# A change to a kernel

A Trainium2 kernel in raw Bass. Each change is traced through the code before it is run; then its result is given, and at the end why.

## The inputs

The reference program's inputs, by name, type and shape:

~~~text
L0_attn_x: float32 [4, 1024, 128]
L0_attn_qkv_w: float32 [384, 128]
L0_attn_temperature: float32 [16, 1, 1]
L0_attn_proj_w: float32 [128, 128]
L0_attn_proj_b: float32 [128]
L0_ffn_weight_q: int8 [128, 128]
L0_ffn_weight_scale: float32 [128]
L0_ffn_bias: float32 [128]
L1_attn_Wq: float32 [128, 128]
L1_attn_Wk: float32 [128, 128]
L1_attn_Wv: float32 [128, 128]
L1_attn_q_gamma: float32 [8]
L1_attn_q_beta: float32 [8]
L1_attn_k_gamma: float32 [8]
L1_attn_k_beta: float32 [8]
L1_attn_Wo: float32 [128, 128]
L1_attn_bo: float32 [128]
L1_ffn_w_gate: int32 [384, 128]
L1_ffn_w_up: int32 [384, 128]
L1_ffn_w_down: int32 [128, 384]
~~~

## The kernel

This version passes the check below. Parts that the changes do not touch are left out, as marked.

~~~python
from contextlib import ExitStack
import numpy as np
import concourse.bass as bass
from concourse import mybir
ALU = mybir.AluOpType
ACT = mybir.ActivationFunctionType
AX = mybir.AxisListType
F32 = mybir.dt.float32
F32R = mybir.dt.float32r
BF16 = mybir.dt.bfloat16
I32 = mybir.dt.int32
I8 = mybir.dt.int8
P = 128
B, S, C = 4, 1024, 128
H, D = 16, 8
GH = 4
GB = H // GH
HR = P // GH
SR = HR // 2
HALF = 512
NH2 = S // HALF
KT = S // P
TC = HALF // P
NCH = B * S // HALF
HID = 384
NJ = HID // P
PARTS = 2
PRODUCTS = PARTS * PARTS
SLOTS = 3
PS = 8
KB = 4
VB = 4
BK = HALF // 32
ACC, SIDE = 6, 7
LN_EPS = 1e-5
MAGIC = float(3 << 22)
RSQRT_SEED = 0x5F1FFFF9
RSQRT_STEP = 0.703952253
BOUND = 60.0
MARGIN = 1.01
NR = GH * TC
CHUNKS = [(0, 0), (0, 1), (0, 2), (0, 3), (1, 0), (0, 4), (1, 1), (0, 5),
          (1, 2), (0, 6), (1, 3), (0, 7), (1, 4), (1, 5), (1, 6), (1, 7)]
PASSES = [(layer, c // NH2, c % NH2, g) for layer, c in CHUNKS for g in range(GB)]
NP = len(PASSES)
def keys_of(layer, qh):
    return HALF * (qh + 1) if layer else S
# ... lines 48 to 62 left out
        tiles, at = [], 0
# ... lines 64 to 69 left out
STEPS = []
# ... lines 71 to 73 left out
NS = len(STEPS)
HOLDS = [[s for s in range(NS) if p_ in [x[0] for x in STEPS[s][1]]] for p_ in range(NP)]
FIRST, LAST_STEP = [x[0] for x in HOLDS], [x[-1] for x in HOLDS]
STEPS = [(*x, FIRST[x[0]] == s, LAST_STEP[x[0]] == s) for s, x in enumerate(STEPS)]
MASKED = [2 * sum(x[3] for x in STEPS[:s + 1]) for s in range(NS)]
def passes_of(layer, c):
    return [p for p, (l, b, qh, g) in enumerate(PASSES) if (l, b * NH2 + qh) == (layer, c)]
def first_slot(p):
    return (2 * FIRST[p] - 3) // 2 if p else 0
LN_UNITS = [("dve", n, 0) for n in ("ln_stats", "ln_aggr", "ln_rs1", "ln_rs2", "ln_out")]
QKT = [("pe", "qkT", 1), ("pe", "qkT", 0)]
PREP = [("pe", "qkv", t) for t in range(TC)] + \
       [("dve", n, 0) for n in ("square", "norms", "rs1", "rs2", "scale")] + QKT
MID = LN_UNITS + \
# ... lines 88 to 92 left out
LAST = LN_UNITS + [("pe", "normT", 0)] + \
# ... lines 94 to 96 left out
CONSTS = [("dve", "weights", 0), ("dve", "centre", 0), ("dve", "rot", 0), ("dve", "rot", 1)]
UNITS = {"prep": PREP, "mid": MID, "last": LAST, "consts": CONSTS}
def lane(name, c):
    return "mid" if (name, c) == ("last", NCH - 2) else name
def norm_number(name, c):
    return c + 1 if name == "mid" or c < NCH - 2 else NCH + 1 if c == NCH - 2 else NCH - 1
TANH_AT = 2
def ends_pair(s):
    return STEPS[s][5] and STEPS[s][0] % 2 == 1
PE_US = {"qkT": 0.6, "normT": 0.6, "qkv": 0.9, "proj": 1.15, "xqT": 0.4, "ffn": 0.4, "gate": 0.7, "up": 0.7, "down": 0.95}
READ_US = {"qkT": 1.5, "normT": 0.65, "qkv": 0.6, "proj": 0.75, "xqT": 0.45, "ffn": 1.2, "gate": 0.75, "up": 1.5, "down": 0.35}
DVE_US = {"ln_stats": 0.9, "ln_aggr": 0.8, "ln_out": 1.2, "ln_out_x": 1.2, "ln_out_y": 1.2, "amax": 1.2, "quant": 1.0,
# ... lines 109 to 111 left out
SMALL_OPS = {"ln_rs1": 4, "ln_rs2": 4, "rs1": 5, "rs2": 4}
def read_us(name, what):
    return 1.5 if (name, what) == ("last", "normT") else READ_US[what]
def dve_us(what, s):
    if what in SMALL_OPS:
        return SMALL_OPS[what] * (0.36 if STEPS[min(s, NS - 1)][3] else 0.21)
    return DVE_US[what]
def act_time(s):
    return 2 * (0.12 + 2 * STEPS[s][2] * 0.00077)
FIRST_KEYS = [("prep", 1, "pe", "qkT", 1), ("prep", 1, "dve", "scale_q", 0), ("prep", 1, "pe", "qkT", 0)]
BRANCHED = 7
# ... lines 123 to 125 left out
        after = first_slot(passes_of(0, c // NH2 * NH2 - NH2 - 1)[-1]) + 3 if c >= 2 * NH2 else BRANCHED
        jobs.append(dict(name="prep", c=c, after=after, due=first_slot(passes_of(0, c // NH2 * NH2)[0]) - 4))
    for c in range(NCH):
        after = LAST_STEP[passes_of(0, c)[-1]] + 4
        jobs.append(dict(name="mid", c=c, after=after, due=min(first_slot(passes_of(1, c)[0]) - 4, after + 28)))
    for c in range(NCH - 1):
        after = LAST_STEP[passes_of(1, c)[-1]] + 4
# ... lines 133 to 135 left out
        j.update(n=0, ready=0.0)
# ... lines 137 to 142 left out
    def slots_left(j):
        return sum(REST if e == "pe" else 0.6 for e, what, k in UNITS[j["name"]][j["n"]:])
# ... lines 145 to 165 left out
        def fits(j, by):
            name, c = j["name"], j["c"]
            e, what, k = UNITS[name][j["n"]]
            if e != "pe" or max(j["ready"], bank, j.get(k, 0.0) - 0.7 if what == "up" else 0.0) > by:
                return False
            if lane(name, c) == "mid" and name == "last" and what in ("normT", "gate", "up"):
                used = "down" if what == "up" else "up"
                if any(x["name"] == "last" and x["c"] < c and used in [u[1] for u in UNITS["last"][x["n"]:]] for x in jobs):
                    return False
            return True
# ... lines 176 to 239 left out
SLACK, LATE, OVER, TURN_BY, END, FREE, AHEAD, GAIN, REST = 0.2, 1.5, 1.6, 1.6, 60, 3, 0.0, -0.2, 1.0
SIDE_ORDER, JOBS, FRONT, BETWEEN = side_order()
LEFT = [(j["name"], j["c"], *u) for j in JOBS for u in j["left"]]
LEFT_DOWN = [x[4] for x in LEFT if x[2] == "pe"]
LEFT = [x for x in LEFT if x[2] != "pe"]
LEFT_FIRST = max(len(LEFT) - 3, 0)
assert all(x[:3] == ("last", NCH - 2, "dve") for x in LEFT) and (not LEFT or LEFT[-1][3] == "ln_out_y"), LEFT
assert LEFT_DOWN == list(range(TC - len(LEFT_DOWN), TC)), LEFT_DOWN
def number_fills():
    out, n = {}, 0
    for name, c, e, what, k in [x for items in SIDE_ORDER for x in items]:
        if e == "pe":
            out[name, c, what, k] = n
            n += 1
    return out
FILL = number_fills()
def slot_of(name, c, what, k):
    for s, items in enumerate(SIDE_ORDER):
        for x in items:
            if (x[0], x[1], x[3], x[4]) == (name, c, what, k):
                return s
    assert (name, c) in (("prep", 0), ("prep", 1), ("last", NCH - 1)) or (name, c, "dve", what, k) in LEFT or what == "down", (name, c, what, k)
    return -1 if name == "prep" else NS + 1
def check_order():
    for p, (layer, b, qh, g) in enumerate(PASSES):
        job = ("prep", "mid")[layer]
        if p >= GB:
            for c in range(b * NH2, b * NH2 + (NH2 if layer == 0 else qh + 1)):
                assert slot_of(job, c, "qkT", 0) < first_slot(p) - 1, (p, c)
        for c in range((b + 2) * NH2, min((b + 3) * NH2, NCH)):
            assert slot_of(job, c, "qkv", TC - 1) > LAST_STEP[p - VB] + 4 if p >= VB else True, (p, c)
    outs = [slot_of("last", c, "ln_out_y", 1) for c in range(NCH)]
    assert outs == sorted(outs), outs
check_order()
class Chain:
    def __init__(self, eng, sem):
        self.eng, self.sem, self.n = eng, sem, 0
    def step(self, ins):
        self.n += 1
        ins.then_inc(self.sem, 1)
        return self.n
    def need(self):
        self.eng.wait_ge(self.sem, self.n)
    def link(self, ins):
        self.step(ins)
        self.need()
def bc(ap, shape):
    return ap.to_broadcast(shape)
def rsqrt_first(v, ch, y, x, t):
    ch.link(v.tensor_scalar(y.bitcast(I32), x.bitcast(I32), -0.5, float(RSQRT_SEED), ALU.mult, ALU.add))
    ch.link(v.scalar_tensor_tensor(out=t, in0=y, scalar=-RSQRT_STEP, in1=y, op0=ALU.mult, op1=ALU.mult))
    ch.link(v.tensor_tensor(t, t, x, ALU.mult))
    ch.link(v.scalar_tensor_tensor(out=y, in0=t, scalar=RSQRT_STEP * 2.38924456, in1=y, op0=ALU.add, op1=ALU.mult))
def rsqrt_second(v, ch, y, x, t):
    root = 0.375 ** 0.5
    ch.link(v.scalar_tensor_tensor(out=t, in0=y, scalar=root, in1=y, op0=ALU.mult, op1=ALU.mult))
    ch.link(v.tensor_tensor(t, t, x, ALU.mult))
    ch.link(v.scalar_tensor_tensor(out=t, in0=t, scalar=-1.25 / root, in1=t, op0=ALU.add, op1=ALU.mult))
    ch.link(v.scalar_tensor_tensor(out=y, in0=t, scalar=1.875, in1=y, op0=ALU.add, op1=ALU.mult))
def program(nc, a, ctx):
    sb = lambda n, s, d: ctx.enter_context(nc.sbuf_tensor(n, s, d))
    sem = lambda n: ctx.enter_context(nc.semaphore(n))
    parts_dram = nc.dram_tensor("parts_scratch", (2, 2, B, GB * P, S), F32, kind="Internal").ap()
    shift_dram = nc.dram_tensor("shift_scratch", (GH * PARTS, HALF), F32, kind="Internal").ap()
    x_all = sb("x_all", [P, NCH, TC, C], F32)
# ... lines 305 to 308 left out
    w_out = sb("w_out", [P, 2, C], F32)
# ... lines 310 to 312 left out
    w_down = sb("w_down", [P, HID], F32)
# ... lines 314 to 319 left out
    ident = sb("ident", [P, P], F32)
# ... lines 321 to 328 left out
    attn = sb("attn", [P, HALF], F32)
# ... lines 330 to 339 left out
    warm = sb("warm", [P, HALF], BF16)
# ... lines 341 to 347 left out
    tok = {}
    for name in ("mid", "last"):
        y12 = sb(f"{name}_y12", [P, 2, TC, C], F32)
        tok[name] = {
            "st": sb(f"{name}_tok", [P, 7, 2 * TC], F32), "bn": sb(f"{name}_bn", [P, TC, 6], F32),
            "y1": y12[:, 0], "y2": y12[:, 1], "both": y12,
        }
# ... lines 355 to 360 left out
    yo = sb("yo", [P, TC, C], F32)
    xq = sb("xq", [P, TC, C], BF16)
    xqT = sb("xqT", [P, HALF], BF16)
    hT = sb("hT", [P, NJ, HALF], F32)
# ... lines 365 to 367 left out
    ps = ctx.enter_context(nc.psum_tensor("ps", [P, 8, HALF], F32))
# ... lines 369 to 371 left out
    def slot(k):
        q = k % SLOTS
        return ps[:, 2 * q:2 * q + 2, :]
# ... lines 375 to 389 left out
    head_turned, end_filled, h_ready, end_down = sem("head_turned"), sem("end_filled"), sem("h_ready"), sem("end_down")
    end_attn, end_proj, end_norm, end_turned = sem("end_attn"), sem("end_proj"), sem("end_norm"), sem("end_turned")
    end_high, end_low = sem("end_high"), sem("end_low")
    end_shift, end_norm_act, out_act = sem("end_shift"), sem("end_norm_act"), sem("out_act")
# ... lines 394 to 402 left out
    xq_ready = sem("xq_ready")
    bias_added = sem("bias_added")
    attn_ready, norm_ready = sem("attn_ready"), {n: sem(f"{n}_norm") for n in tok}
    gate_copied, tanh_ready, out_ready, y_out = sem("gate_copied"), sem("tanh_ready"), sem("out_ready"), sem("y_out")
    row_scores, row_read, shift_made = sem("row_scores"), sem("row_read"), sem("shift_made")
    shiftT_ps, shift_copied, shift_own = sem("shiftT_ps"), sem("shift_copied"), sem("shift_own")
    shift_out, shift_in = sem("shift_out"), sem("shift_in")
    POOL_CONSTS = 11
    WARM = (10, 4, 0, 22, 7)
    NLATE = 9
    layer_job = ("prep", "mid")
    buffers = lambda name, c: job["mid" if (name, c) == ("prep", 1) else name]
    PAIR = 2 * P
    pair = lambda h: slice(h * PAIR, (h + 1) * PAIR)
    tiles = lambda h: slice(2 * h, 2 * h + 2)
    PROJ_BANK, TURN_BANK, DOWN_BANKS = (2, 3), (4, 5), ((ACC, SIDE), (0, 1))
    HOLD = (9, 22 - 4 * len(LEFT_DOWN), 2, 6, 6)
    th_of = lambda j: th[:, 0, :] if j == 0 else th_end[j - 1]
    tiles_of = lambda c: slice((c % NH2) * TC, (c % NH2 + 1) * TC)
    def chunks_needed(layer, b, qh):
        return b * NH2 + (NH2 if layer == 0 else qh + 1)
    def first_rows(eng, p, u, dst, y):
        part = job["prep"]["part"][p * HR:(p + 1) * HR, u, y % PARTS if u else y // PARTS, :]
        eng.dma_start(dst[y:P:PRODUCTS, p, 0:HALF].bitcast(F32), part.bitcast(F32)).then_inc(rows_in[p], 16)
    def parts_sent(eng, name, u, n):
        pools = (name, u) == ("prep", 1) and n > 1
        eng.wait_ge(parts_out[name][u], 16 * PARTS * (n - pools))
        if pools:
            eng.wait_ge(second_k_out, 16 * PARTS)
    def send_parts(eng, name, c, u):
        eng.wait_ge(parts_ready[name], c * 2 + (2 - u))
        view = parts_dram[layer_job.index(name), u, c // NH2].rearrange("(r y) s -> r y s", y=PRODUCTS)
        for p in range(PARTS):
            y = slice(p, PRODUCTS, PARTS) if u else slice(p * PARTS, (p + 1) * PARTS)
            eng.dma_start(view[:, y, (c % NH2) * HALF:(c % NH2 + 1) * HALF],
                         bc(buffers(name, c)["part"][:, u, p, :].bitcast(F32).unsqueeze(1), [P, PARTS, HALF])
                         ).then_inc(second_k_out if (name, c, u) == ("prep", 1, 1) else parts_out[name][u], 16)
    block = ctx.enter_context(nc.Block())
    @block.sync
    def _(sp):
        def load_x(c):
            if c >= 2:
                sp.wait_ge(qkv_copied["prep"], c - 1)
            sp.dma_start(xT[:, c % 2, :], a["xT"][:, c * HALF:(c + 1) * HALF]).then_inc(x_in[c % 2], 16)
        def rows(p, u, dst, cols, done):
            layer, b, qh, g = PASSES[p]
            sp.dma_start(dst.bitcast(F32), parts_dram[layer, u, b, g * P:(g + 1) * P, cols]).then_inc(done, 16)
        def load_rows(p):
            layer, b, qh, g = PASSES[p]
            for u in range(2):
                parts_sent(sp, layer_job[layer], u, chunks_needed(layer, b, qh))
            if p >= KB:
                sp.wait_ge(scores_ready, 2 * (LAST_STEP[p - KB] + 1))
            keys = keys_of(layer, qh)
            rows(p, 1, k_st[:, p % KB, 0:keys], slice(0, keys), rows_in[p % KB])
            rows(p, 0, q_st[:, p % KB, :], slice(qh * HALF, (qh + 1) * HALF), rows_in[p % KB])
        def store_parts(name, c, u):
            send_parts(sp, name, c, u)
        def store_out(c):
            if c == NCH - 1:
                for h in range(2):
                    sp.wait_ge(*((out_act, 1) if h else (out_ready, c + 1)))
                    sp.dma_start(a["out"][c * HALF + h * PAIR:c * HALF + (h + 1) * PAIR, :].rearrange("(t p) c -> p t c", p=P),
                                 yo[:, tiles(h), :]).then_inc(y_out, 16)
                return
            sp.wait_ge(out_ready, c + 1)
            sp.dma_start(a["out"][c * HALF:(c + 1) * HALF, :].rearrange("(t p) c -> p t c", p=P), yo[:]).then_inc(y_out, 16)
        load_x(0)
        load_x(1)
        for dst, src in ((w_qkv[1], a["w1_qkv"]),
# ... lines 473 to 478 left out
                         (rope[:].rearrange("p t a d -> p t (a d)"), a["rope"].rearrange("(t p) a -> p t a", p=P))):
            sp.dma_start(dst, src).then_inc(late_in, 16)
        load_x(2)
        for u, dst in ((1, k_st), (0, q_st)):
# ... lines 483 to 485 left out
        for u, dst in ((1, k_st), (0, q_st)):
# ... lines 487 to 499 left out
        def shift_rows(p):
            sp.wait_ge(shift_copied, p + 1)
            sp.dma_start(shift_dram.rearrange("r (t q) -> (r t) q", q=P), shiftT[:]).then_inc(shift_out, 16)
            sp.wait_ge(shift_out, p * 16 + 16)
            for h in range(GH):
                sp.dma_start(shift_st[h * HR:h * HR + PARTS, p % 2, :].bitcast(F32),
                             shift_dram[h * PARTS:(h + 1) * PARTS, :]).then_inc(shift_in, 16)
# ... lines 507 to 539 left out
        with sp.Else():
            steps(False)
        sp.wait_ge(y_out, 16 * (NCH + 1))
        for name in job:
            for u in range(2):
                parts_sent(sp, name, u, NCH)
    @block.gpsimd
    def _(pool):
        g_ = nc.gpsimd
        g_.memset(ident[:], 0.0).then_inc(pool_consts, 1)
        pool.wait_ge(pool_consts, 1)
        g_.affine_select(out=ident[:], in_=ident[:], compare_op=ALU.not_equal, fill=1.0, base=0,
# ... lines 552 to 555 left out
        def store_v(name, c):
            pool.wait_ge(qkv_copied[name], c + 1)
            g_.tensor_copy(v_all[:, layer_job.index(name), c // NH2 % 2, tiles_of(c), :],
                           buffers(name, c)["qkv"][:, :, 2 * C:3 * C]).then_inc(v_stored[name], 1)
        def copy_v(p, t):
            layer, b, qh, g = PASSES[p]
            return g_.tensor_copy(v_st[:, p % VB, t, :, p % 2 * SR:p % 2 * SR + D], v_all[:, layer, b % 2, t, g * GH * D:(g + 1) * GH * D]
                                  .rearrange("p t (h d) -> p t h d", d=D))
        def load_v(p):
            layer, b, qh, g = PASSES[p]
            if p >= VB:
                pool.wait_ge(sums_ready, LAST_STEP[p - VB] + 1)
            pool.wait_ge(v_stored[layer_job[layer]], chunks_needed(layer, b, qh))
            copy_v(p, slice(0, keys_of(layer, qh) // P)).then_inc(v_in, 1)
        def add_bias(p):
            layer, b, qh, g = PASSES[p]
            c = b * NH2 + qh
            if p == GB - 1:
                pool.wait_ge(late_in, 16 * NLATE)
                pool.wait_ge(x_first_in, 16)
            elif p == 2 * GB - 1:
                pool.wait_ge(x_rest_in, 16 * (NCH - 1))
            if layer:
                pool.wait_ge(side_filled, FILL["mid", c, "normT", 0] + 1)
            g_.tensor_tensor(x_all[:, c, :, :], x_all[:, c, :, :], bc(vecs[:, 3 * layer, :].unsqueeze(1), [P, TC, C]),
                             ALU.add).then_inc(bias_added, 1)
        def mask(s):
            for pr in range(2):
                k = 2 * s + pr
                pool.wait_ge(probs_ready, k + 1)
                for x, kt, lo, at, n in STEPS[s][1]:
                    block_ = probs[:, k % PS, :, at:at + P]
                    op = g_.affine_select(out=block_, in_=block_, compare_op=ALU.is_ge, fill=0.0, base=0,
                                          pattern=[[0, 2], [1, P]], channel_multiplier=-1)
                op.then_inc(masked, 1)
# ... lines 591 to 602 left out
        g_.affine_select(out=future[:], in_=future[:], compare_op=ALU.is_ge, fill=-1e38, base=0,
                         pattern=[[-1, P]], channel_multiplier=1).then_inc(pool_consts, 1)
        g_.tensor_copy(ident_b[:], ident[:]).then_inc(pool_consts, 1)
        send_parts(pool, "prep", 1, 1)
        pool.wait_ge(pool_consts, 10)
# ... lines 608 to 619 left out
        for _, _, what, n in todo:
# ... lines 621 to 629 left out
    def _(act):
        def tanh(c, j):
            act.wait_ge(gate_copied, c * NJ + j + 1)
            nc.scalar.activation(th[:, j % 2, :], gate_sb[:, j % 2, :], ACT.Tanh, scale=0.5 / 127).then_inc(tanh_ready, 1)
        def head():
            act.dma_start(w_cols[:, 0:3 * C + 1], a["w0_qkv"]).then_inc(w_in, 16)
            act.dma_start(small[:], a["small"].partition_broadcast(P)).then_inc(small_in, 16)
            def square(c, t):
                for u in range(2):
                    done = 2 * (c * TC + t) + u
                    if done:
                        act.wait_ge(norms_ready, done)
                    nc.scalar.activation(squares, ps[:, c * TC + t, u * C:(u + 1) * C], ACT.Square,
                                         accum_out=buffers("prep", c)["st"][:, 0, 2 * t + u:2 * t + u + 1]).then_inc(norms_ready, 1)
            for t in range(TC):
                act.wait_ge(head_qkv, t + 1)
                square(0, t)
            nc.scalar.activation(v_all[:, 0, 0, tiles_of(0), :], ps[:, 0:TC, 2 * C:3 * C], ACT.Copy).then_inc(qkv_copied["prep"], 1)
            for t in range(TC):
                if t == TC - 1:
# ... lines 650 to 653 left out
                square(1, t)
                nc.scalar.activation(buffers("prep", 1)["qkv"][:, t, :], ps[:, TC + t, 0:3 * C], ACT.Copy).then_inc(
                    head_copied if t < TC - 1 else qkv_copied["prep"], 1)
            for u, dst in ((1, k_st), (0, q_st)):
# ... lines 658 to 661 left out
        for s in range(NS):
            p, tiles_, w, m, first, last = STEPS[s]
            for pr in range(2):
                k = 2 * s + pr
# ... lines 666 to 668 left out
                nc.scalar.activation(probs[:, k % PS, :, 0:w], slot(k)[:, :, 0:w], ACT.Exp).then_inc(probs_ready, 1)
            for name, c, e, what, j in SIDE_ORDER[s - TANH_AT] if s >= TANH_AT else []:
                if what == "gate":
                    tanh(c, j)
        for s in range(NS, NS + TANH_AT + 1):
            for name, c, e, what, j in SIDE_ORDER[s - TANH_AT]:
                if what == "gate":
                    tanh(c, j)
        def scaled(t, dst, src):
            return nc.scalar.activation(dst[:, t, :], src[:, t, :], ACT.Identity,
                                        bias=tok["last"]["st"][:, 3, t:t + 1], scale=tok["last"]["st"][:, 2, t:t + 1])
        act.wait_ge(end_shift, 1)
        for t in range(2, TC):
            scaled(t, tok["last"]["y1"], x_all[:, NCH - 1]).then_inc(end_norm_act, 1)
        for h in range(2):
            act.wait_ge(end_turned, h + 1)
            nc.scalar.activation(yTp[:, 0, pair(h)], ps[:, TURN_BANK[h], 0:PAIR], ACT.Copy).then_inc(end_high, 1)
        for j in range(NJ):
            act.wait_ge(end_filled, 2 * j + 1)
            nc.scalar.activation(th_of(j), ps[:, 2 * j, :], ACT.Tanh, scale=0.5 / 127).then_inc(tanh_ready, 1)
        if LEFT:
            act.wait_ge(left_scaled, 1)
            act.wait_ge(y_out, 16 * (NCH - 2))
            for t in range(TC):
                op = nc.scalar.activation(yo[:, t, :], tok["mid"]["y2"][:, t, :], ACT.Identity,
                                          bias=tok["mid"]["st"][:, 3, t:t + 1], scale=tok["mid"]["st"][:, 2, t:t + 1])
            op.then_inc(out_ready, 1)
        act.wait_ge(end_shift, 2)
        act.wait_ge(y_out, 16 * (NCH - 1))
        for t in range(2, TC):
            op = scaled(t, yo, tok["last"]["y2"])
        op.then_inc(out_act, 1)
    @block.tensor
    def _(pe):
        mm, tp = nc.tensor.matmul, nc.tensor.transpose
        def turn4(src, dst, idn):
            for t in range(TC):
                last_ = tp(dst[:, t * P:(t + 1) * P], src(t), idn[:])
            return last_
        def hold(n):
            for _ in range(n):
                mm(ps[:, 0, :], warm[:, 0:P], warm[:], start=True, stop=True)
        def quarters(dst, src, w, first=True, last=True):
            for n in range(P // HR):
                row = slice(n * HR, (n + 1) * HR)
                last_ = mm(dst[row, :], src[:, row], w, start=first, stop=last)
            return last_
        def down(k):
            for j in range(NJ):
                last_ = quarters(side[:, k * P:(k + 1) * P], hT[:, j, k * P:(k + 1) * P], w_down[:, j * P:(j + 1) * P],
                                 j == 0, j == NJ - 1)
            return last_
        def end():
            pe.wait_ge(probs_ready, 2 * NS)
            hold(HOLD[0])
            pe.wait_ge(side_read, len(FILL))
            for h in range(2):
                pe.wait_ge(end_attn, h + 1)
                for t in range(2 * h, 2 * h + 2):
                    last_ = mm(ps[:, PROJ_BANK[h], t % 2 * P:(t % 2 + 1) * P], attn[:, t * P:(t + 1) * P], w_out[:, 1, :],
                               start=True, stop=True)
                last_.then_inc(end_proj, 1)
            for k in LEFT_DOWN:
                last_ = down(k)
            if LEFT_DOWN:
                last_.then_inc(left_filled, 1)
            hold(HOLD[1])
            for t in range(TC):
                pe.wait_ge(*((end_norm, t + 1) if t < 2 else (end_norm_act, t - 1)))
                last_ = tp(ps[:, TURN_BANK[t // 2], t % 2 * P:(t % 2 + 1) * P], tok["last"]["y1"][:, t, :], ident[:])
                if t % 2:
                    last_.then_inc(end_turned, 1)
            hold(HOLD[2])
            part = lambda u, j, n: mm(ps[:, 2 * j + u, :], w_hid[:, u, j * P:(j + 1) * P], yTp[:, n, :],
                                      start=(n == 0), stop=(n == PARTS - 1))
            pe.wait_ge(end_high, 2)
            for u in range(2):
                part(u, 0, 0)
            pe.wait_ge(end_low, 2)
            for u in range(2):
                part(u, 0, 1).then_inc(end_filled, 1)
            for j in range(1, NJ):
                for u in range(2):
                    part(u, j, 0)
                    part(u, j, 1).then_inc(end_filled, 1)
            for j in range(NJ):
                pe.wait_ge(h_ready, j + 1)
                for t in range(TC):
                    last_ = mm(ps[:, DOWN_BANKS[t // 2][t % 2], 0:P], hT[:, j, t * P:(t + 1) * P],
                               w_down[:, j * P:(j + 1) * P], start=(j == 0), stop=(j == NJ - 1))
                    if j == NJ - 1 and t % 2:
                        last_.then_inc(end_down, 1)
                if j < NJ - 1:
                    for _ in range(HOLD[3 + j]):
                        mm(ps[:, SIDE, 0:P], warm[:, 0:P], warm[:, 0:P], start=False, stop=False)
        def stage(name, c, what, k):
            fill = FILL[name, c, what, k]
            if fill:
                pe.wait_ge(side_read, fill)
            if what == "proj":
                layer, b, qh, g = PASSES[k]
                if k == GB - 1:
                    pe.wait_ge(late_consts, 1)
                pe.wait_ge(attn_ready, k // GB + 1)
                for t in range(TC):
                    last_ = quarters(side[:, t * P:(t + 1) * P], attn[:, t * P:(t + 1) * P], w_out[:, layer, :])
            elif what == "normT":
                pe.wait_ge(norm_ready[lane(name, c)], norm_number(name, c))
                last_ = turn4(lambda t: x_all[:, c, t, :] if name == "mid" else tok[lane(name, c)]["y1"][:, t, :], side, ident)
            elif what == "xqT":
                pe.wait_ge(xq_ready, c + 1)
                last_ = turn4(lambda t: xq[:, t, :], side_b, ident_b)
            elif what == "ffn":
                for t in range(TC):
                    last_ = mm(side[:, t * P:(t + 1) * P], xqT[:, t * P:(t + 1) * P], w_ffn[:], start=True, stop=True)
            elif what == "qkv":
                src = xT[:, c % 2] if name == "prep" else yT
                if name == "prep" and k == 0:
                    pe.wait_ge(x_in[c % 2], c // 2 * 16 + 16)
                last_ = quarters(side[:, 0:3 * C], src[:, k * P:(k + 1) * P], w_qkv[0 if name == "prep" else 1])
            elif what == "qkT":
                pe.wait_ge(qk_ready[name], 2 * c + 2 - k)
                last_ = turn4(lambda t: buffers(name, c)["qk"][:, t, k * C:(k + 1) * C], side, ident)
            elif what in ("gate", "up"):
                for n in range(PARTS):
                    last_ = mm(side, w_hid[:, 0 if what == "gate" else 1, k * P:(k + 1) * P], yTp[:, n, :],
                               start=(n == 0), stop=(n == PARTS - 1))
            elif what == "down":
                last_ = down(k)
            last_.then_inc(side_filled, 1)
        def scores(k, shifted):
            s, tiles_ = k // 2, STEPS[k // 2][1]
# ... lines 801 to 811 left out
            for p, kt, lo, at, n in tiles_:
                for e in range(2):
# ... lines 814 to 817 left out
                    if shifted:
                        row = slice(h * HR, h * HR + PARTS)
                        last_ = mm(slot(k)[:, e, at:at + n], ones_st[row, :], shift_st[row, p % 2, lo:HALF], start=False, stop=True)
            last_.then_inc(scores_ready, 1)
        def sums(s):
            _, tiles_, w, m, _, _ = STEPS[s]
# ... lines 824 to 834 left out
            for x, (p, kt, lo, at, n) in enumerate(tiles_):
                for h in range(GH):
                    last_ = mm(acc[HR * h:HR * (h + 1), lo:HALF], v_st[:, p % VB, kt, h, :],
                               probs[:, (2 * s + h // 2) % PS, h % 2, at:at + n], start=FIRST[p] == s and p % 2 == 0 and x == 0,
                               stop=LAST_STEP[p] == s and p % 2 == 1 and x == len(tiles_) - 1, skip_group_check=True)
            last_.then_inc(sums_ready, 1)
        def shifts(p):
            layer, b, qh, g = PASSES[p]
# ... lines 843 to 851 left out
            for r in range(NR):
# ... lines 853 to 857 left out
                for kh in range(-(-keys // HALF)):
                    w = min(HALF, keys - kh * HALF)
                    last_ = mm(ps[:, 2 * (r % 2) + kh, 0:w], q_st[row, p % KB, t * P:(t + 1) * P],
                               k_st[row, p % KB, kh * HALF:kh * HALF + w], start=True, stop=True)
                last_.then_inc(row_scores, 1)
            pe.wait_ge(shift_made, p + 1)
            tp(ps[:, 4, 0:P], shift_parts[:].bitcast(F32).rearrange("p z h a t -> p (z h a t)"), ident[:]).then_inc(shiftT_ps, 1)
            pe.wait_ge(shift_in, 64 * (p + 1))
        def keep_warm(n, bank):
            for _ in range(n):
                mm(ps[:, bank, :], warm[:, 0:P], warm[:], start=True, stop=True)
# ... lines 869 to 871 left out
        for c in range(2):
            pe.wait_ge(x_in[c], 16)
            for t in range(TC):
                mm(ps[:, c * TC + t, 0:3 * C], xT[:, c, t * P:(t + 1) * P], w_qkv[0],
                   start=True, stop=True).then_inc(head_qkv, 1)
        pe.wait_ge(pool_consts, 2)
        for u in (1, 0):
            pe.wait_ge(head_copied, 2 - u)
            keep_warm(WARM[2 - u], TC + 1 - u)
            pe.wait_ge(qk_ready["prep"], 2 - u)
            turn4(lambda t: job["prep"]["qk"][:, t, u * C:(u + 1) * C], head_bank[u], ident).then_inc(head_turned, 1)
        pe.wait_ge(qkv_copied["prep"], 1)
        keep_warm(WARM[3], 0)
# ... lines 885 to 919 left out
    def _(dve):
        v = nc.vector
        tt, ts, stt = v.tensor_tensor, v.tensor_scalar, v.scalar_tensor_tensor
        chain = {n: Chain(dve, own[n]) for n in own}
        cc = Chain(dve, sem("consts_own"))
        shift_chain = Chain(dve, shift_own)
        def first_consts():
            v.memset(warm[:], 0.0).then_inc(warm_ready, 1)
            ch = cc
            dve.wait_ge(w_in, 16)
            ch.link(v.reciprocal(tcol, tcol))
            ch.link(ts(tcol, tcol, 1.0 / D, None, ALU.mult))
            dve.sem_inc(tcol_made, 1)
            dve.wait_ge(small_in, 16)
            ch.link(v.reciprocal(temp, temp))
            ch.link(ts(gb[:, :, 0, :], gb[:, :, 0, :], float(D) ** -0.5, None, ALU.mult))
# ... lines 936 to 977 left out
        side_t = side.rearrange("p (t c) -> p t c", t=TC)
        def layernorm(name, what, src, dst):
            ch, s_, bn = chain[name], tok[name]["st"], tok[name]["bn"]
            if what == "ln_stats":
                for t in range(TC):
                    ch.step(v.bn_stats(bn[:, t, :], src[:, t, :]))
                ch.need()
            elif what == "ln_aggr":
                for t in range(TC):
                    ch.step(v.bn_aggr(s_[:, 0, 2 * t:2 * t + 2], bn[:, t, :]))
                ch.need()
                mv = s_[:, 0, :].rearrange("p (t a) -> p t a", a=2)
                ch.link(ts(s_[:, 1, 0:TC], mv[:, :, 1], LN_EPS, None, ALU.add))
            elif what == "ln_rs1":
                rsqrt_first(v, ch, s_[:, 2, 0:TC], s_[:, 1, 0:TC], s_[:, 3, 0:TC])
            elif what == "ln_rs2":
                rsqrt_second(v, ch, s_[:, 2, 0:TC], s_[:, 1, 0:TC], s_[:, 3, 0:TC])
            else:
                for t in range(TC):
                    ch.step(ts(dst[:, t, :], src[:, t, :], s_[:, 0, 2 * t:2 * t + 1], s_[:, 2, t:t + 1],
                               ALU.subtract, ALU.mult))
                ch.need()
# ... lines 1000 to 1048 left out
        def whole_chunk(what, p):
# ... lines 1050 to 1059 left out
            else:
                v.transpose(attn[:], heads_t[:]).then_inc(attn_ready, 1)
        def piece(name, c, what, k):
            if name == "consts":
# ... lines 1064 to 1068 left out
            else:
# ... lines 1070 to 1085 left out
                elif what == "amax":
                    amax, xs, rs = s_[:, 4, 0:TC], s_[:, 5, 0:TC], s_[:, 6, 0:TC]
                    ch.link(v.tensor_reduce(amax, y1, AX.X, ALU.max, apply_absolute_value=True))
                    ch.link(ts(xs, amax, 1e-6, 1.0 / 127, ALU.max, ALU.mult))
                    ch.link(v.reciprocal(rs, xs))
                elif what == "quant":
                    for t in range(TC):
                        ch.step(ts(y2[:, t, :], y1[:, t, :], s_[:, 6, t:t + 1], 127.0, ALU.mult, ALU.min))
                    ch.need()
                elif what == "round":
                    ch.link(ts(y2, y2, -128.0, MAGIC, ALU.max, ALU.add))
                    ch.link(ts(xq[:], y2, -MAGIC, None, ALU.add))
                    dve.sem_inc(xq_ready, 1)
                elif what == "ffn_bias":
                    ch.link(tt(y1, y1, bc(vecs[:, 2, :].unsqueeze(1), [P, TC, C]), ALU.add))
                elif what == "add":
                    ch.link(tt(y2, y2, y1, ALU.add))
        def end():
            ch, b, x = chain["last"], tok["last"], x_all[:, NCH - 1]
            for h in range(2):
                v.transpose(attn[:, pair(h)], heads_t[:, pair(h)]).then_inc(end_attn, 1)
            dve.wait_ge(bias_added, NP // GB)
            for h in range(2):
                dve.wait_ge(end_proj, h + 1)
                ch.link(tt(x[:, tiles(h), :], ps[:, PROJ_BANK[h], 0:PAIR].rearrange("p (t c) -> p t c", t=2), x[:, tiles(h), :], ALU.add))
                for t in range(2 * h, 2 * h + 2):
                    ch.step(v.bn_stats(b["bn"][:, t, :], x[:, t, :]))
            ch.need()
            for what in ("ln_aggr", "ln_rs1", "ln_rs2"):
                layernorm("last", what, x, None)
            shift = lambda s_: stt(out=s_[:, 3, 0:TC], in0=s_[:, 0, 0:2 * TC:2], scalar=-1.0, in1=s_[:, 2, 0:TC],
                                   op0=ALU.mult, op1=ALU.mult)
            shift(b["st"]).then_inc(end_shift, 1)
            for t in range(2):
                ts(b["y1"][:, t, :], x[:, t, :], b["st"][:, 0, 2 * t:2 * t + 1], b["st"][:, 2, t:t + 1],
                   ALU.subtract, ALU.mult).then_inc(end_norm, 1)
            other, left = tok["mid"], slice(TC - len(LEFT_DOWN), TC)
            if LEFT_DOWN:
                dve.wait_ge(left_filled, 1)
                chain["mid"].link(tt(other["y2"][:, left, :], side_t[:, left, :], other["y1"][:, left, :], ALU.add))
            for h in range(2):
                dve.wait_ge(end_high, h + 1)
                tt(yTp[:, 1, pair(h)], ps[:, TURN_BANK[h], 0:PAIR], yTp[:, 0, pair(h)].bitcast(F32), ALU.subtract).then_inc(end_low, 1)
            units(LEFT[:LEFT_FIRST])
            for j in range(NJ):
                dve.wait_ge(tanh_ready, NJ * (NCH - 1) + j + 1)
                ch.link(stt(out=th_of(j), in0=th_of(j), scalar=1.0, in1=ps[:, 2 * j, :], op0=ALU.add, op1=ALU.mult))
                dve.wait_ge(end_filled, 2 * j + 2)
                stt(out=hT[:, j, :], in0=ps[:, 2 * j + 1, :], scalar=0.5 / 127 ** 3, in1=th_of(j), op0=ALU.mult,
                    op1=ALU.mult).then_inc(h_ready, 1)
            units(LEFT[LEFT_FIRST:-1])
            if LEFT:
                shift(other["st"]).then_inc(left_scaled, 1)
            dve.wait_ge(end_norm, 2)
            dve.wait_ge(end_norm_act, 2)
            for h in range(2):
                dve.wait_ge(end_down, h + 1)
                ch.link(tt(b["y2"][:, tiles(h), :], ps[:, DOWN_BANKS[h][0]:DOWN_BANKS[h][1] + 1, 0:P],
                           b["y1"][:, tiles(h), :], ALU.add))
                for t in range(2 * h, 2 * h + 2):
                    ch.step(v.bn_stats(b["bn"][:, t, :], b["y2"][:, t, :]))
            ch.need()
            for what in ("ln_aggr", "ln_rs1", "ln_rs2"):
                layernorm("last", what, b["y2"], None)
            shift(b["st"]).then_inc(end_shift, 1)
            dve.wait_ge(y_out, 16 * (NCH - 1))
            for t in range(2):
                op = ts(yo[:, t, :], b["y2"][:, t, :], b["st"][:, 0, 2 * t:2 * t + 1], b["st"][:, 2, t:t + 1], ALU.subtract, ALU.mult)
                if t % 2:
                    op.then_inc(out_ready, 1)
                else:
                    ch.step(op)
        def read(name, c, what, k):
            fill = FILL[name, c, what, k]
            got = lambda: dve.wait_ge(side_read, fill + 1)
            dve.wait_ge(side_filled, fill + 1)
            if what == "proj":
                layer, b, qh, g = PASSES[k]
                dve.wait_ge(bias_added, k // GB + 1)
                x = x_all[:, b * NH2 + qh, :, :]
                tt(x, side_t, x, ALU.add).then_inc(side_read, 1)
                got()
            elif what == "normT" and name == "last":
                ch = chain[lane(name, c)]
                ch.link(v.tensor_copy(yTp[:, 0, :], side))
                tt(yTp[:, 1, :], side, yTp[:, 0, :].bitcast(F32), ALU.subtract).then_inc(side_read, 1)
            elif what == "normT":
                v.tensor_copy(yT[:], side).then_inc(side_read, 1)
            elif what == "xqT":
                v.tensor_copy(xqT[:], side_b).then_inc(side_read, 1)
            elif what == "ffn":
                ch, y2, xs = chain[name], tok[name]["y2"], tok[name]["st"][:, 5, 0:TC]
                for t in range(TC):
                    op = stt(out=y2[:, t, :], in0=side_t[:, t, :], scalar=xs[:, t:t + 1], in1=vecs[:, 1, :],
                             op0=ALU.mult, op1=ALU.mult)
                    op.then_inc(side_read, 1) if t == TC - 1 else ch.step(op)
                ch.need()
                got()
# ... lines 1184 to 1192 left out
            elif what == "qkT":
# ... lines 1194 to 1204 left out
                if name == "prep" and k == 0:
                    ch.link(ts(part[:, 0, 0, :], side, tcol, None, ALU.mult))
                    stt(out=part[:, 0, 1, :], in0=side, scalar=tcol, in1=part[:, 0, 0, :].bitcast(F32), op0=ALU.mult,
                        op1=ALU.subtract).then_inc(side_read, 1)
                else:
                    ch.link(v.tensor_copy(part[:, k, 0, :], side))
                    tt(part[:, k, 1, :], side, part[:, k, 0, :].bitcast(F32), ALU.subtract).then_inc(side_read, 1)
                got()
                dve.sem_inc(parts_ready[name], 1)
# ... lines 1214 to 1217 left out
            elif what == "up":
                dve.wait_ge(tanh_ready, c * NJ + (k + 1))
                chain[lane(name, c)].link(stt(out=th[:, k % 2, :], in0=th[:, k % 2, :], scalar=1.0, in1=gate_sb[:, k % 2, :], op0=ALU.add, op1=ALU.mult))
                stt(out=hT[:, k, :], in0=side, scalar=0.5 / 127 ** 3, in1=th[:, k % 2, :], op0=ALU.mult,
                    op1=ALU.mult).then_inc(side_read, 1)
            elif what == "down":
                b = tok[lane(name, c)]
                tt(b["y2"][:, k, :], side_t[:, k, :], b["y1"][:, k, :], ALU.add).then_inc(side_read, 1)
                if k == TC - 1:
                    got()
        def shifts(p):
# ... lines 1229 to 1232 left out
            for r in range(NR):
# ... lines 1234 to 1239 left out
                v.tensor_reduce(row_max[:, h, t:t + 1], row[:, 0:keys], AX.X, ALU.max,
                                negate=True).then_inc(row_read, 1)
            dve.wait_ge(row_read, (p + 1) * NR)
            m = row_max[:]
            ch.link(v.tensor_copy(shift_parts[:, 0, :, 0, :], m))
            tt(shift_parts[:, 0, :, 1, :], m, shift_parts[:, 0, :, 0, :].bitcast(F32),
               ALU.subtract).then_inc(shift_made, 1)
            dve.wait_ge(shiftT_ps, p + 1)
            ch.link(v.tensor_copy(shiftT[:], ps[0:GH * PARTS * TC, 4, 0:P]))
            dve.sem_inc(shift_copied, 1)
        def units(items):
            for name, c, e, what, k in items:
                read(name, c, what, k) if e == "pe" else piece(name, c, what, k)
# ... lines 1253 to 1273 left out
        def steps(shifted):
            for s in range(NS + 1):
                if shifted:
                    for p in range(NP):
                        if first_slot(p) == s:
                            shifts(p)
                units([x for x in SIDE_ORDER[s] if x not in FIRST_KEYS])
            end()
# ... lines 1282 to 1285 left out
        for n, ch in chain.items():
# ... lines 1287 to 1290 left out
def rope_table():
    pos = np.arange(S, dtype=np.float32)[:, None]
    di = np.arange(0, D, 2, dtype=np.float32) / np.float32(D)
    theta = pos * np.exp(-di * np.float32(np.log(10000.0)), dtype=np.float32)
    cos = np.repeat(np.cos(theta), 2, axis=1)
    sin = np.repeat(np.sin(theta), 2, axis=1)
    sin[:, :D // 2] *= -1
    return np.ascontiguousarray(np.concatenate([cos, sin], axis=1), dtype=np.float32)
def rows_by_pass(w):
    return w.reshape(GB, GH, D, C).transpose(1, 0, 2, 3).reshape(P, C)
def kernel(**inputs):
# ... lines 1302 to 1320 left out
    a = {k: nc.dram_tensor("in_" + k, v.shape, mybir.dt.from_np(v.dtype), kind="ExternalInput").ap() for k, v in arrays.items()}
    a["out"] = nc.dram_tensor("out", (B * S, C), F32, kind="ExternalOutput").ap()
# ... lines 1323 to 1327 left out
~~~

## The check

Each version is built for the chip and then run in the instruction-level simulator with its race detector on. The run must end, and the outputs must be finite and agree with the reference within bounds. A version can fail by a data race, a semaphore race, a deadlock, NaN or inf, wrong values, a read of memory that it has not written, or a refusal by the build. The simulator fills memory that was never written with NaN and refuses most reads of bytes that still belong to an earlier tile. The race detector takes semaphore waits and drains, with what follows from them, as order. Queue order serves between TensorE's matmuls and transposes, except in the row-tile case below; on another engine it does not order a compute instruction's write after an earlier compute instruction's read, whatever the distance. It also counts as data races, when nothing orders them, two engines on one PSUM bank and 32-partition quadrant, reads included; two matmuls from different row tiles of one tiling mode into one bank and quadrant; and two Pool instructions in which different Q7 cores both read or both write the same 16 partitions, the cores being counted from each operand's start partition. A wait on an engine's compute instruction covers its earlier compute instructions. Most reads of SBUF or PSUM bytes last written under another tensor's name are refused, padding included.

## Change 1, to the kernel above

~~~diff
--- before.py
+++ after.py
@@ -415,8 +415,8 @@
     PAIR = 2 * P
     pair = lambda h: slice(h * PAIR, (h + 1) * PAIR)
     tiles = lambda h: slice(2 * h, 2 * h + 2)
-    PROJ_BANK, TURN_BANK, DOWN_BANKS = (2, 3), (4, 5), ((ACC, SIDE), (0, 1))
-    HOLD = (9, 22 - 4 * len(LEFT_DOWN), 2, 6, 6)
+    TURN_BANK, DOWN_BANK = (4, 5), (ACC, SIDE, 0, 1)
+    HOLD = (5, 18 - 4 * len(LEFT_DOWN), 2, 2, 6)
     th_of = lambda j: th[:, 0, :] if j == 0 else th_end[j - 1]
     tiles_of = lambda c: slice((c % NH2) * TC, (c % NH2 + 1) * TC)
     def chunks_needed(layer, b, qh):
@@ -675,11 +675,11 @@
                 if what == "gate":
                     tanh(c, j)
         def scaled(t, dst, src):
-            return nc.scalar.activation(dst[:, t, :], src[:, t, :], ACT.Identity,
+            return nc.scalar.activation(dst, src, ACT.Identity,
                                         bias=tok["last"]["st"][:, 3, t:t + 1], scale=tok["last"]["st"][:, 2, t:t + 1])
         act.wait_ge(end_shift, 1)
         for t in range(2, TC):
-            scaled(t, tok["last"]["y1"], x_all[:, NCH - 1]).then_inc(end_norm_act, 1)
+            scaled(t, tok["last"]["y1"][:, t, :], ps[:, t, 0:P]).then_inc(end_norm_act, 1)
         for h in range(2):
             act.wait_ge(end_turned, h + 1)
             nc.scalar.activation(yTp[:, 0, pair(h)], ps[:, TURN_BANK[h], 0:PAIR], ACT.Copy).then_inc(end_high, 1)
@@ -696,7 +696,7 @@
         act.wait_ge(end_shift, 2)
         act.wait_ge(y_out, 16 * (NCH - 1))
         for t in range(2, TC):
-            op = scaled(t, yo, tok["last"]["y2"])
+            op = scaled(t, yo[:, t, :], ps[:, DOWN_BANK[t], 0:P])
         op.then_inc(out_act, 1)
     @block.tensor
     def _(pe):
@@ -705,9 +705,9 @@
             for t in range(TC):
                 last_ = tp(dst[:, t * P:(t + 1) * P], src(t), idn[:])
             return last_
-        def hold(n):
+        def hold(n, bank):
             for _ in range(n):
-                mm(ps[:, 0, :], warm[:, 0:P], warm[:], start=True, stop=True)
+                mm(ps[:, bank, :], warm[:, 0:P], warm[:], start=True, stop=True)
         def quarters(dst, src, w, first=True, last=True):
             for n in range(P // HR):
                 row = slice(n * HR, (n + 1) * HR)
@@ -720,25 +720,26 @@
             return last_
         def end():
             pe.wait_ge(probs_ready, 2 * NS)
-            hold(HOLD[0])
+            pe.wait_ge(bias_added, NP // GB)
+            for t in range(TC):
+                mm(ps[:, t, 0:P], ident[:], x_all[:, NCH - 1, t, :], start=True, stop=False)
+            hold(HOLD[0], TURN_BANK[0])
             pe.wait_ge(side_read, len(FILL))
             for h in range(2):
                 pe.wait_ge(end_attn, h + 1)
                 for t in range(2 * h, 2 * h + 2):
-                    last_ = mm(ps[:, PROJ_BANK[h], t % 2 * P:(t % 2 + 1) * P], attn[:, t * P:(t + 1) * P], w_out[:, 1, :],
-                               start=True, stop=True)
-                last_.then_inc(end_proj, 1)
+                    mm(ps[:, t, 0:P], attn[:, t * P:(t + 1) * P], w_out[:, 1, :], start=False, stop=True).then_inc(end_proj, 1)
             for k in LEFT_DOWN:
                 last_ = down(k)
             if LEFT_DOWN:
                 last_.then_inc(left_filled, 1)
-            hold(HOLD[1])
+            hold(HOLD[1], TURN_BANK[0])
             for t in range(TC):
                 pe.wait_ge(*((end_norm, t + 1) if t < 2 else (end_norm_act, t - 1)))
                 last_ = tp(ps[:, TURN_BANK[t // 2], t % 2 * P:(t % 2 + 1) * P], tok["last"]["y1"][:, t, :], ident[:])
                 if t % 2:
                     last_.then_inc(end_turned, 1)
-            hold(HOLD[2])
+            hold(HOLD[2], 0)
             part = lambda u, j, n: mm(ps[:, 2 * j + u, :], w_hid[:, u, j * P:(j + 1) * P], yTp[:, n, :],
                                       start=(n == 0), stop=(n == PARTS - 1))
             pe.wait_ge(end_high, 2)
@@ -751,16 +752,20 @@
                 for u in range(2):
                     part(u, j, 0)
                     part(u, j, 1).then_inc(end_filled, 1)
+            residual = lambda t: mm(ps[:, DOWN_BANK[t], 0:P], ident[:], tok["last"]["y1"][:, t, :], start=True, stop=False)
+            for t in range(2):
+                residual(t)
             for j in range(NJ):
                 pe.wait_ge(h_ready, j + 1)
                 for t in range(TC):
-                    last_ = mm(ps[:, DOWN_BANKS[t // 2][t % 2], 0:P], hT[:, j, t * P:(t + 1) * P],
-                               w_down[:, j * P:(j + 1) * P], start=(j == 0), stop=(j == NJ - 1))
-                    if j == NJ - 1 and t % 2:
+                    if j == 0 and t >= 2:
+                        residual(t)
+                    last_ = mm(ps[:, DOWN_BANK[t], 0:P], hT[:, j, t * P:(t + 1) * P],
+                               w_down[:, j * P:(j + 1) * P], start=False, stop=(j == NJ - 1))
+                    if j == NJ - 1:
                         last_.then_inc(end_down, 1)
-                if j < NJ - 1:
-                    for _ in range(HOLD[3 + j]):
-                        mm(ps[:, SIDE, 0:P], warm[:, 0:P], warm[:, 0:P], start=False, stop=False)
+                for _ in range(HOLD[3 + j] if j < NJ - 1 else 0):
+                    mm(ps[:, SIDE, 0:P], warm[:, 0:P], warm[:, 0:P], start=False, stop=False)
         def stage(name, c, what, k):
             fill = FILL[name, c, what, k]
             if fill:
@@ -1101,23 +1106,20 @@
                 elif what == "add":
                     ch.link(tt(y2, y2, y1, ALU.add))
         def end():
-            ch, b, x = chain["last"], tok["last"], x_all[:, NCH - 1]
+            ch, b = chain["last"], tok["last"]
             for h in range(2):
                 v.transpose(attn[:, pair(h)], heads_t[:, pair(h)]).then_inc(end_attn, 1)
-            dve.wait_ge(bias_added, NP // GB)
-            for h in range(2):
-                dve.wait_ge(end_proj, h + 1)
-                ch.link(tt(x[:, tiles(h), :], ps[:, PROJ_BANK[h], 0:PAIR].rearrange("p (t c) -> p t c", t=2), x[:, tiles(h), :], ALU.add))
-                for t in range(2 * h, 2 * h + 2):
-                    ch.step(v.bn_stats(b["bn"][:, t, :], x[:, t, :]))
+            for t in range(TC):
+                dve.wait_ge(end_proj, t + 1)
+                ch.step(v.bn_stats(b["bn"][:, t, :], ps[:, t, 0:P]))
             ch.need()
             for what in ("ln_aggr", "ln_rs1", "ln_rs2"):
-                layernorm("last", what, x, None)
+                layernorm("last", what, None, None)
             shift = lambda s_: stt(out=s_[:, 3, 0:TC], in0=s_[:, 0, 0:2 * TC:2], scalar=-1.0, in1=s_[:, 2, 0:TC],
                                    op0=ALU.mult, op1=ALU.mult)
             shift(b["st"]).then_inc(end_shift, 1)
             for t in range(2):
-                ts(b["y1"][:, t, :], x[:, t, :], b["st"][:, 0, 2 * t:2 * t + 1], b["st"][:, 2, t:t + 1],
+                ts(b["y1"][:, t, :], ps[:, t, 0:P], b["st"][:, 0, 2 * t:2 * t + 1], b["st"][:, 2, t:t + 1],
                    ALU.subtract, ALU.mult).then_inc(end_norm, 1)
             other, left = tok["mid"], slice(TC - len(LEFT_DOWN), TC)
             if LEFT_DOWN:
@@ -1136,21 +1138,16 @@
             units(LEFT[LEFT_FIRST:-1])
             if LEFT:
                 shift(other["st"]).then_inc(left_scaled, 1)
-            dve.wait_ge(end_norm, 2)
-            dve.wait_ge(end_norm_act, 2)
-            for h in range(2):
-                dve.wait_ge(end_down, h + 1)
-                ch.link(tt(b["y2"][:, tiles(h), :], ps[:, DOWN_BANKS[h][0]:DOWN_BANKS[h][1] + 1, 0:P],
-                           b["y1"][:, tiles(h), :], ALU.add))
-                for t in range(2 * h, 2 * h + 2):
-                    ch.step(v.bn_stats(b["bn"][:, t, :], b["y2"][:, t, :]))
+            for t in range(TC):
+                dve.wait_ge(end_down, t + 1)
+                ch.step(v.bn_stats(b["bn"][:, t, :], ps[:, DOWN_BANK[t], 0:P]))
             ch.need()
             for what in ("ln_aggr", "ln_rs1", "ln_rs2"):
-                layernorm("last", what, b["y2"], None)
+                layernorm("last", what, None, None)
             shift(b["st"]).then_inc(end_shift, 1)
             dve.wait_ge(y_out, 16 * (NCH - 1))
             for t in range(2):
-                op = ts(yo[:, t, :], b["y2"][:, t, :], b["st"][:, 0, 2 * t:2 * t + 1], b["st"][:, 2, t:t + 1], ALU.subtract, ALU.mult)
+                op = ts(yo[:, t, :], ps[:, DOWN_BANK[t], 0:P], b["st"][:, 0, 2 * t:2 * t + 1], b["st"][:, 2, t:t + 1], ALU.subtract, ALU.mult)
                 if t % 2:
                     op.then_inc(out_ready, 1)
                 else:
~~~

### Trace

1. The diff, hunk by hunk.
 - Constants: `PROJ_BANK` goes, `DOWN_BANK = (6, 7, 0, 1)` is one bank per token tile, and `HOLD` counts change.
 - ACT: `scaled` takes APs. Its first use reads `ps[:, t, 0:P]` for t=2,3, its second `ps[:, DOWN_BANK[t], 0:P]`.
 - PE: `hold` takes a bank. `end` waits on `bias_added`, puts `x_all` into banks 0..3 through `ident`, accumulates the projection, and increments `end_proj` 4 times.
 - PE: `residual` puts `y1` into the down banks, and `end_down` gets 4 increments.
 - DVE: both adds go, statistics and normalised tiles read PSUM, and the waits on `bias_added`, `end_norm` and `end_norm_act` go.

2. Who last used banks 0..4 when PE enters `end`? `slot(k)` spans banks 0 to 5, and ACT reads them with Exp. `pe.wait_ge(probs_ready, 2 * NS)` covers every Exp. Side fills use bank 7 and the sums bank 6. The row-tiled score matmuls lie before those Exps, so the full-K identity matmuls do not meet them unordered. Bodies of `scores` and `steps` are partly left out; the printed slots suffice here.

3. Who writes the new operands? `ident` comes from Pool, and PE has passed `pool.consts` through `pe.wait_ge(pool_consts, 2)`. `x_all[:, 7]` last gets the layer-1 bias from Pool. CHUNKS has 16 entries, GB=4, NP=64, so `NP // GB` = 16, and (1,7) is the last chunk: value 16 is its bias. Pool's add follows the mid normT fill, itself after the layer-0 DVE projection. Both operands are float32, 128x128, in SBUF, with a PSUM output, which is legal on TensorE.

4. Can `pe.wait_ge(bias_added, 16)` close a cycle? Pool's `add_bias(63)` prints one wait on PE: `side_filled` for mid 7 normT, a fill counted in FILL. PE's next wait is `side_read, len(FILL)`, so all fills are issued before `end`. The other Pool work waits on probs, sums and qkv, on `side_filled` for the earlier biases, on `v_stored`, `pool_consts` and the input loads, and on `parts_ready` in `send_parts`. None of these needs `end_attn` or anything later. The Pool loop order is partly left out; the printed waits show no dependence on PE's end section.

5. Does a hold spoil an open accumulation? For t=0..3, the identity matmul has start=True in bank t. The holds then write bank 4, not 0. The projection for t has start=False in bank t, columns 0:128, whose bits were set by the identity matmul. By the Trainium skill's PSUM page, a start clears only its own bank × quadrants, so banks 0..3 keep their bits. Each result is x + projection.

6. Bank sharing during the first norm. `end_proj` goes 1,2,3,4. DVE waits t+1 and reads bank t, while PE writes bank t+1 or later, bank 7 (`down`) or bank 4 (holds). ACT reads banks 2,3 only after `end_shift` 1, which the DVE shift raises after `ch.need()` on all four statistics. DVE then reads banks 0,1. The pairs are disjoint.

7. `hold(HOLD[2], 0)` overwrites bank 0, read by DVE for y1 tile 0. Is it released? The transposes for t=0,1 wait for `end_norm` 1,2, and t=2,3 for `end_norm_act` 1,2. So all four banks are released before this hold. Gate/up part j=1 into banks 2,3 is covered likewise. Part j=2 uses 4,5, whose readers end at `end_high` 2 and `end_low` 2, both waited.

8. `residual(0)` and `residual(1)` run before any `h_ready`, in banks 6 and 7. Bank 6's DVE reads precede `end_attn` 2, since a wait covers the earlier DVE instructions. Bank 7 may hold LEFT_DOWN output, which DVE reads with the linked `side_t[:, left, :]` add. That add precedes both `end_low` increments, and PE has waited `end_low` 2. The y1 tiles 0,1 come from DVE under `end_norm`, and 2,3 from ACT under `end_norm_act`; PE has waited both.

9. `residual(2)` and `residual(3)` write banks 0 and 1 at j=0, after `h_ready` 1. ACT's tanh read bank 0, DVE waited on its `tanh_ready`, read bank 0 and then bank 1, and the last raises `h_ready`. Both banks are free. DVE goes on with banks 2 to 5.

10. Accumulation by hand: bank 6 gets residual (start), then j=0,1,2 with start=False, stop at j=2. Bank 7 is the same with warm matmuls between. `warm` is memset 0.0, so zeros are added inside an open group. At j=2 the range is 0, and HOLD[5] is not indexed. HOLD[3], HOLD[4] are 2 and 6. HOLD[1] is at least 2, as LEFT_DOWN has at most four entries.

11. Second norm. `end_down` reaches 1,2,3,4 at j=2; DVE reads banks 6,7,0,1 in turn while PE writes only later ones. ACT reads 0,1 after `end_shift` 2, DVE reads 6,7 for `yo` tiles 0,1. No bank is shared, and no PE write follows in `end`.

12. The removed DVE waits: did they protect more than y1? The second layernorm rewrites `st` rows 0 to 3, which ACT read in the first `scaled` and DVE read in its own y1 `ts`. Queue order does not cover a DVE write after its own read. ACT: `end_high` is raised after `scaled` in ACT's stream, and DVE waits `end_high` 2. DVE's own reads: `end_norm` 2 is waited by PE, whose transposes raise `end_turned`, then ACT `end_high`, then DVE. PE's `end_down` repeats that order. The st row 3 write-after-write follows the same path.

13. `bias_added` dropped on DVE: `end` no longer touches `x_all` there. `bn` was read by linked `bn_aggr` before its rewrite. `layernorm("last", what, None, None)` with ln_aggr, ln_rs1, ln_rs2 never touches src or dst.

14. Operand rules. `bn_stats` takes one float32 PSUM tensor, and `ts` one PSUM tensor with SBUF pointer scalars. ACT reads float32 PSUM with SBUF bias and scale. All allowed by the Trainium skill's PSUM page. No SBUF space is added.

15. Values: PSUM holds x plus projection, and y1 plus down, the quantities the removed adds produced. Differences are in rounding order only, through float32 multiplications by 1 and 0.

16. Weighing: no fault was found. The riskiest new accesses are the early `residual(1)` into bank 7, closed by `pe.wait_ge(end_low, 2)`, and the rewrite of `st` without the old waits, closed by `dve.wait_ge(end_high, h + 1)`. The forecast is a pass, with some doubt left for the unseen Pool order.

Verdict before the run: it passes the check (chance of passing: 90 in 100).

### Result

The version passed the check. It also gave the right result on a Trainium2 chip.

## Why change 1 passed

A near version failed with a data race:

~~~text
PsumBankConflict: PSUM bank conflict (core 0): PE WRITE(ps) and the earlier Activation READ(ps) both use PSUM bank 2, partitions 0-31, and nothing orders them: the earlier instruction is Activation instruction #855 and engine PE is only synchronized with Activation instructions through #854.
Prior Instruction I-4275 : ACT Activation wait:S[end_filled]>=3 out=[dt.float32@xT_set:[[1024, 128], [1, 512]]] in=[dt.float32@ps_set+1024:[[4096, 128], [1, 512]], 0, 0.003937007874015748, 0] func=ActivationFunctionType.Tanh  update:S[tanh_ready]++1
[cut]
~~~

From that version to this one:

~~~diff
--- before.py
+++ after.py
@@ -417,5 +417,5 @@
     tiles = lambda h: slice(2 * h, 2 * h + 2)
     TURN_BANK, DOWN_BANK = (4, 5), (ACC, SIDE, 0, 1)
-    HOLD = (9, 22 - 4 * len(LEFT_DOWN), 2, 6, 6)
+    HOLD = (5, 18 - 4 * len(LEFT_DOWN), 2, 2, 6)
     th_of = lambda j: th[:, 0, :] if j == 0 else th_end[j - 1]
     tiles_of = lambda c: slice((c % NH2) * TC, (c % NH2 + 1) * TC)
@@ -766,5 +766,5 @@
                         last_.then_inc(end_down, 1)
                 for _ in range(HOLD[3 + j] if j < NJ - 1 else 0):
-                    mm(ps[:, 2, 0:P], warm[:, 0:P], warm[:, 0:P], start=True, stop=True)
+                    mm(ps[:, SIDE, 0:P], warm[:, 0:P], warm[:, 0:P], start=False, stop=False)
         def stage(name, c, what, k):
             fill = FILL[name, c, what, k]
~~~

The change could most easily have broken in the warm-up matmuls between the `down` rounds. After j=0, PE has waited only for `h_ready` 1. That covers the tanh of j=0, through DVE's `tanh_ready` wait, but not the tanh of j=1, which reads `ps[:, 2 * j, :]`, bank 2.

The near version wrote these fillers into `ps[:, 2, 0:P]`. Its message names that pair: a PE write against the Activation Tanh waiting for `end_filled` >= 3 and reading `ps_set+1024`, which is bank 2 at 512 floats a bank. PE was synchronized only through #854, likely the tanh of j=0.

This version writes `mm(ps[:, SIDE, 0:P], ..., start=False, stop=False)`. Bank 7 was released by DVE before `end_low` 2, and is next read only after `end_down` 2.

Bank 7 also holds tile 1's open sum. `start=False` keeps the bits set by `residual(1)`, and `warm` is zero, so the fillers add nothing. A start there would discard the partial sum, by the Trainium skill's PSUM page.

The deciding rule, that two engines may not use one bank and quadrant unordered, comes from the message and from that page. The `HOLD` counts change timing only and order nothing.

The trace in hindsight. The forecast was right. Steps 8 and 10 decided it: bank 7 is free of readers, and the fillers add zeros to an open sum with `start=False`. Step 9 notes that DVE is still on banks 2 to 5, yet no step says that ACT's tanh of j=1 may still be reading bank 2 when the fillers run, which is what the near version hit. Steps 2, 4 and 8 lean on partly left-out code: the score matmuls, Pool's loop order, and the reads of bank 6. The pass settles the doubt in step 4 about a cycle through `bias_added` for the path that this run took. The chip run, reported as right, supports the values in step 15.

To carry over. When filler matmuls are placed between waits, check their bank against readers on every engine that the last wait does not cover. If they share a bank with an open sum, check that they omit the start flag and add zeros.
